# A change to a kernel

A Trainium2 kernel in raw Bass. Each change is traced through the code before it is run; then its result is given, and at the end why.

## The inputs

The reference program's inputs, by name, type and shape:

~~~text
x: float32 [2, 256, 256]
fside_BxSxS_0: float32 [2, 256, 256]
ctx_1024: float32 [2, 4096, 256]
L0_xattn_Wq: float32 [256, 256]
L0_xattn_bq: float32 [256]
L0_xattn_Wk: float32 [256, 256]
L0_xattn_bk: float32 [256]
L0_xattn_Wv: float32 [256, 256]
L0_xattn_bv: float32 [256]
L0_xattn_Wp: float32 [256, 256]
L0_xattn_bp: float32 [256]
L0_attn_q_w: float32 [256, 256]
L0_attn_q_b: float32 [256]
L0_attn_k_w: float32 [256, 256]
L0_attn_k_b: float32 [256]
L0_attn_v_w: float32 [256, 256]
L0_attn_v_b: float32 [256]
L0_attn_o_w: float32 [256, 256]
L0_attn_o_b: float32 [256]
L0_ffn_w1s: float32 [256, 1024]
L0_ffn_w2s: float32 [256, 1024]
L0_ffn_w3s: float32 [1024, 256]
L0_ffn_W1: float32 [8, 256, 1024]
L0_ffn_W2: float32 [8, 256, 1024]
L0_ffn_W3: float32 [8, 1024, 256]
L0_ffn_Wg: float32 [256, 8]
L1_xattn_w_q: float32 [256, 256]
L1_xattn_b_q: float32 [256]
L1_xattn_w_k: float32 [256, 256]
L1_xattn_b_k: float32 [256]
L1_xattn_w_v: float32 [256, 256]
L1_xattn_b_v: float32 [256]
L1_xattn_w_o: float32 [256, 256]
L1_xattn_b_o: float32 [256]
L1_attn_Wqkv: float32 [768, 256]
L1_attn_bqkv: float32 [768]
L1_attn_Wout: float32 [256, 256]
L1_attn_bout: float32 [256]
L1_attn_Wimp: float32 [1, 256]
L1_attn_bimp: float32 [1]
L1_attn_Walpha: float32 [16, 256]
L1_attn_balpha: float32 [16]
L1_attn_spike_threshold: float32 []
L1_attn_log_k: float32 [16]
L1_attn_qk_scale: float32 []
L1_ffn_W_r: float32 [256, 256]
L1_ffn_W_k: float32 [256, 256]
L1_ffn_W_v: float32 [256, 256]
L1_ffn_mu_r: float32 [256]
L1_ffn_mu_k: float32 [256]
L2_xattn_Wq: float32 [256, 256]
L2_xattn_bq: float32 [256]
L2_xattn_Aq: float32 [16, 256]
L2_xattn_Bq: float32 [256, 16]
L2_xattn_Wf: float32 [512, 256]
L2_xattn_bf: float32 [512]
L2_xattn_Af: float32 [16, 256]
L2_xattn_Bf: float32 [512, 16]
L2_xattn_Wp: float32 [256, 256]
L2_xattn_bp: float32 [256]
L2_xattn_Ap: float32 [16, 256]
L2_xattn_Bp: float32 [256, 16]
L2_attn_W_in: float32 [256, 1024]
L2_attn_conv_w: float32 [512, 1, 4]
L2_attn_conv_b: float32 [512]
L2_attn_W_x: float32 [512, 33]
L2_attn_W_dt: float32 [512, 1]
L2_attn_b_dt: float32 [512]
L2_attn_A_log: float32 [16]
L2_attn_D: float32 [512]
L2_attn_W_out: float32 [512, 256]
L2_ffn_Wg: float32 [256, 8]
L2_ffn_W1: float32 [8, 256, 1024]
L2_ffn_b1: float32 [8, 1024]
L2_ffn_W2: float32 [8, 1024, 256]
L2_ffn_b2: float32 [8, 256]
L3_xattn_q_w: float32 [256, 256]
L3_xattn_k_w: float32 [256, 256]
L3_xattn_norm_w: float32 [256]
L3_xattn_gate_w: float32 [256, 256]
L3_xattn_gate_b: float32 [256]
L3_attn_Wq: float32 [256, 512]
L3_attn_Wk: float32 [256, 512]
L3_attn_Wv: float32 [256, 512]
L3_attn_Wo: float32 [512, 256]
L3_ffn_Wq: float32 [256, 256]
L3_ffn_Wk_c: float32 [256, 64]
L3_ffn_Wv_c: float32 [256, 64]
L3_ffn_Wk: float32 [64, 256]
L3_ffn_Wv: float32 [64, 256]
L3_ffn_Wo: float32 [256, 256]
L3_ffn_W_shared_in: float32 [256, 1024]
L3_ffn_W_shared_out: float32 [512, 256]
L3_ffn_W1_shared: float32 [256, 1024]
L3_ffn_W2_experts: float32 [8, 512, 256]
L3_ffn_Wg_gate: float32 [256, 2]
L3_ffn_We_gate: float32 [256, 8]
L3_ffn_group_bias: float32 [2]
L3_ffn_expert_bias: float32 [8]
L3_ffn_norm1_w: float32 [256]
L3_ffn_norm2_w: float32 [256]
~~~

## The kernel

This version passes the check below. Parts that the changes do not touch are left out, as marked.

~~~python
from contextlib import ExitStack, contextmanager
import concourse.bass as bass
import numpy as np
from concourse import mybir
F32 = mybir.dt.float32
ACT = mybir.ActivationFunctionType
ALU = mybir.AluOpType
AX = mybir.AxisListType
P = 128
B = 2
T = 256
C = 256
# ... lines 13 to 17 left out
S = 4096
ST = S // P
E = 8
# ... lines 21 to 24 left out
def stage(nc, *names):
    with ExitStack() as es:
        sems = [es.enter_context(nc.semaphore(n)) for n in names]
        nums = [s.num for s in sems]
# ... lines 29 to 31 left out
class Steps:
    def __init__(self, engine, done):
        self.engine, self.done, self.n = engine, done, 0
    def __call__(self, instruction):
        self.n += 1
        instruction.then_inc(self.done, 1)
        self.engine.wait_ge(self.done, self.n)
# ... lines 39 to 73 left out
def normalize(nc, K, X, xn, xnT, eps, rms=False, w=None):
    with pool(nc, f"nrm{nc.next_id()}") as p:
# ... lines 76 to 80 left out
        shift = p.sb("shift", [P, NT])
        sq = p.sb("sq", [P, C])
        psT = p.ps("psT", [P, KC, 512])
        with stage(nc, "dve_step", "var_ready", "sd_ready", "rows_ready", "turned", "stored") as \
                (block, dve_step, var_ready, sd_ready, rows_ready, turned, stored):
            @block.vector
            def _(dve):
# ... lines 88 to 96 left out
                if rms:
                    step(nc.vector.tensor_tensor(shift[:], mv[:, :, 0], mv[:, :, 0], ALU.mult))
                    step(nc.vector.tensor_tensor(shift[:], shift[:], mv[:, :, 1], ALU.add))
                    nc.vector.tensor_scalar(var[:], shift[:], eps, None, ALU.add).then_inc(var_ready, 1)
# ... lines 101 to 127 left out
def gemms(nc, K, jobs, ring=4):
# ... lines 129 to 175 left out
def project_T(W, n_out, xT, evac, engine, cols=NTOK, kc=KC):
    return [(P, cols, [(W[:, k, m * P:(m + 1) * P], xT[:, k, 0:cols]) for k in range(kc)], evac(m), engine)
            for m in range(n_out // P)]
def project_rows(W, n_out, xT, evac, engine, bias=None, tiles=NT, kc=KC, ones=None):
# ... lines 180 to 191 left out
def store_parts(nc, K, jobs, SLOTS=6):
# ... lines 193 to 236 left out
                                            ALU.subtract).then_inc(third_ready, 1)
                for n, (m, w, _, bias, _) in enumerate(jobs):
                    dve.wait_ge(first_ready, n + 1)
                    if n >= 2:
                        dve.wait_ge(third_ready, n - 1)
                    dst, src, first = left[0:m, n % 2, 0:w], banks[0:m, n % RING, 0:w], parts[0:m, n % SLOTS, 0, 0:w]
                    if bias is None:
                        nc.vector.tensor_tensor(dst, src, first, ALU.subtract).then_inc(rest_ready, 1)
                    else:
                        nc.vector.scalar_tensor_tensor(out=dst, in0=src, scalar=bias, in1=first, op0=ALU.add, op1=ALU.subtract).then_inc(rest_ready, 1)
                    if n:
                        third(n - 1)
                third(len(jobs) - 1)
            @block.sync
            def _(sp):
                for n, (m, w, _, _, dst) in enumerate(jobs):
                    sp.wait_ge(third_ready, n + 1)
                    sp.dma_start(dst, parts[0:m, n % SLOTS, :, 0:w]).then_inc(stored[n % SLOTS], 16)
                for i in range(min(SLOTS, len(jobs))):
                    sp.wait_ge(stored[i], 16 * len(range(i, len(jobs), SLOTS)))
def key_pieces(dst, scratch, h, cols):
    return [(dst[i * D:(i + 1) * D], scratch[part, h * D:(h + 1) * D, cols]) for i, part in enumerate(K_PARTS)]
def stack_pieces(dst, scratch, parts, cols=slice(0, NTOK), c=0, chunks=1):
    return [(dst[i * D:(i + 1) * D], scratch[part, :, cols].rearrange("(h c d) n -> c d h n", c=chunks, d=D)[c])
            for i, part in enumerate(parts)]
class LongItem:
    heads = 1
    def __init__(self, n, key_tiles, q, k, v):
        self.n, self.key_tiles, self.q, self.k, self.v = n, key_tiles, q, k, v
        self.full = key_tiles // 8
        self.tail = key_tiles % 8
        self.units = -(-key_tiles // 4)
        self.parts = self.full + (1 if self.tail else 0)
    def maxima(self, s):
        if s < TB * self.full:
            t, c = s // self.full, s % self.full
            q = self.q[:, t * P:(t + 1) * P]
            mms = [(i * 512, q, self.k[:, c * 1024 + i * 512:c * 1024 + (i + 1) * 512]) for i in range(2)]
            return mms, (lambda ps: ps, lambda parts: parts[:, t, c:c + 1])
        w = self.tail * P
        mms = [(t * 512, self.q[:, t * P:(t + 1) * P], self.k[:, self.full * 1024:self.full * 1024 + w]) for t in range(TB)]
        return mms, (lambda ps: ps.rearrange("p (t n) -> p t n", t=TB)[:, :, 0:w], lambda parts: parts[:, :, self.full])
    def tiles(self, s):
        return range(4 * s, min(4 * s + 4, self.key_tiles))
    def scores(self, s):
        return [(i * T, self.k[:, kt * P:(kt + 1) * P], self.q) for i, kt in enumerate(self.tiles(s))]
    def values(self, s):
        return [(i * T, self.v(kt), kt % 4, kt < 4, kt >= self.key_tiles - 4) for i, kt in enumerate(self.tiles(s))]
    def combine(self):
        return [("comb", self.n % 4)]
def long_attention(nc, K, items, outs, scale, key_loads, next_loads, lead=2):
    N, n = len(items), items[0].units
    G = N * n
    COLS = items[0].heads * TB
    PARTS = items[0].parts
    GROUP = 4 // items[0].heads
    R = items[0].q.shape[0]
    SLOTS, NP, MR = 3, 3, 4
    ahead = n + lead
    order = [("max", a) for a in range(min(ahead, G))]
    for g in range(G):
        if g + ahead < G:
            order.append(("max", g + ahead))
        order.append(("score", g))
    place = {unit: i for i, unit in enumerate(order)}
    with pool(nc, f"sta{nc.next_id()}") as p:
        psS = p.ps("psS", [P, SLOTS, 1024])
        psO = p.ps("psO", [P, 2, T])
        psM = p.ps("psM", [P, 512])
        parts = p.sb("parts", [P, COLS, PARTS])
        neg = p.sb("neg", [P, COLS])
        rest = p.sb("rest", [P, COLS])
        split = p.sb("split", [P, MR, COLS, 3], BF16)
        probs = p.sb("probs", [P, NP, 1024])
        OT = p.sb("OT", [P, T])
        num = p.sb("num", [P, 2, T])
        den = p.sb("den", [P, 2, T])
        with stage(nc, "dve_step", "unit_ready", "max_taken", "max_split", "max_turned", "shifted", "probs_ready",
                   "probs_used", "o_copied", "combined", "n_copied", "sums_ready", "sums_read", "inverted", "out_ready",
                   "next_loaded", "keys0", "keys1", "keys2") as \
# ... lines 317 to 324 stand in the diff
                    if i >= 3:
                        sp.wait_ge(unit_ready, place["score", (i - 2) * n - 1] + 1)
                    for dst, src in key_loads(i):
                        sp.dma_start(dst, src).then_inc(keys[i % 3], 16)
                    if i == 2:
                        for dst, src in next_loads:
                            sp.dma_start(dst, src).then_inc(next_loaded, 16)
                sp.wait_ge(next_loaded, 16 * len(next_loads))
            @block.tensor
            def _(pe):
                def free_slot(at):
                    if at >= SLOTS:
                        kind, u = order[at - SLOTS]
                        pe.wait_ge(max_taken if kind == "max" else probs_ready, u + 1)
                def emit(kind, u):
                    at = place[kind, u]
                    free_slot(at)
                    item, s = items[u // n], u % n
                    mms = item.maxima(s)[0] if kind == "max" else item.scores(s)
                    for col, lhsT, rhs in mms:
                        last = nc.tensor.matmul(psS[:, at % SLOTS, col:col + rhs.shape[1]], lhsT, rhs, start=True, stop=True)
                    last.then_inc(unit_ready, 1)
                def maxima(u):
                    if u % n == 0:
                        i = u // n
                        pe.wait_ge(keys[i % 3], 16 * len(key_loads(i)) * (i // 3 + 1))
                    emit("max", u)
                def values(u):
                    pe.wait_ge(probs_ready, u + 1)
                    for col, v, group, first, final in items[u // n].values(u % n):
                        last = nc.tensor.matmul(psO[32 * group:32 * group + 32, 0, :], v, probs[:, u % NP, col:col + T],
                                                start=first, stop=final)
                    last.then_inc(probs_used, 1)
                def combine(h):
                    pe.wait_ge(o_copied, h + 1)
                    for comb, row in items[h].combine():
# ... lines 361 to 383 stand in the diff
                for g in range(G):
                    if g + ahead < G:
# ... lines 386 to 391 stand in the diff
                        if (g - 1) % n == 0 and h:
                            combine(h - 1)
                        values(g - 1)
                    if (g + 1) % n == 0 and (g + 1) // n < N:
# ... lines 396 to 401 stand in the diff
                def take(u):
                    at = place["max", u]
                    dve.wait_ge(unit_ready, at + 1)
                    item = items[u // n]
                    view, into = item.maxima(u % n)[1]
                    src = psS[:, at % SLOTS, :]
                    nc.vector.tensor_reduce(into(parts), view(src), AX.X, ALU.max).then_inc(max_taken, 1)
                    if (u + 1) % n == 0:
                        h = u // n
                        dve.wait_ge(max_taken, u + 1)
                        if h >= MR:
                            dve.wait_ge(max_turned, h - MR + 1)
                        m = split[:, h % MR, :, :]
                        step(nc.vector.tensor_reduce(neg[:], parts[:], AX.X, ALU.max, negate=True))
                        step(nc.vector.tensor_copy(m[:, :, 0], neg[:]))
                        step(nc.vector.tensor_tensor(rest[:], neg[:], m[:, :, 0], ALU.subtract))
                        step(nc.vector.tensor_copy(m[:, :, 1], rest[:]))
                        nc.vector.tensor_tensor(m[:, :, 2], rest[:], m[:, :, 1], ALU.subtract).then_inc(max_split, 1)
                def shift(h):
                    dve.wait_ge(max_turned, h + 1)
                    nc.vector.tensor_copy(items[h].q[SHIFT:SHIFT + 3, :], psM[SHIFT:SHIFT + 3, 0:COLS * P]).then_inc(shifted, 1)
                def invert(g):
                    dve.wait_ge(sums_read, g + 1)
                    nc.vector.reciprocal(den[:, g % 2, :], den[:, g % 2, :]).then_inc(inverted, 1)
                for u in range(min(ahead, G)):
                    take(u)
                shift(0)
                for g in range(G):
                    if g + ahead < G:
                        take(g + ahead)
                    if g > n and (g - 2) % n == 0 and (g - 2) // n % GROUP == 0:
                        invert((g - 2) // n // GROUP - 1)
                    if (g + 1) % n == 0 and (g + 1) // n < N:
                        shift((g + 1) // n)
                invert(N // GROUP - 1)
            @block.scalar
            def _(act):
                def copy_o(h):
                    act.wait_ge(probs_used, (h + 1) * n)
# ... lines 441 to 452 stand in the diff
                    h = (g - 1) // n
# ... lines 454 to 459 stand in the diff
                    act.wait_ge(unit_ready, place["score", g] + 1)
# ... lines 461 to 469 stand in the diff
                    gp.wait_ge(inverted, g + 1)
                    nc.gpsimd.tensor_tensor(outs[g], num[:, g % 2, :], den[:, g % 2, :], ALU.mult).then_inc(out_ready, 1)
                gp.wait_ge(out_ready, N // GROUP)
def short_attention(nc, K, q, k, values, outs, scale, mask, HP=2 * D):
    CHUNKS = HP // (2 * D)
    PAIRS = H // 2
    N = B * PAIRS
    GROUP = P // HP // 2
    SLOTS, NP, MR, LEAD = 3, 3, 4, 3
    order = [("max", u) for u in range(LEAD)]
    for u in range(N):
        if u + LEAD < N:
            order.append(("max", u + LEAD))
        order.append(("score", u))
    place = {unit: i for i, unit in enumerate(order)}
    heads = [[(u // PAIRS, u % PAIRS * 2 + j) for j in range(2)] for u in range(N)]
    def products(left, right, masks, u):
        out = []
        for j, (b, h) in enumerate(heads[u]):
            if mask:
                out.append((j * 512, K["ident16"], masks, True, False))
            for t in range(TB):
                for c in range(CHUNKS):
                    out.append((j * 512 + t * T, left(c, b, h)[:, t * P:(t + 1) * P], right(c, b, h), not mask and c == 0,
                                c == CHUNKS - 1 and (not mask or t == TB - 1)))
        return out
    with pool(nc, f"sht{nc.next_id()}") as p:
        psS = p.ps("psS", [P, SLOTS, 1024])
        psO = p.ps("psO", [P, 512])
        psM = p.ps("psM", [P, 512])
        neg = p.sb("neg", [P, 2 * TB])
        rest = p.sb("rest", [P, 2 * TB])
        split = p.sb("split", [P, MR, 2 * TB, 3], BF16)
        probs = p.sb("probs", [P, NP, 1024])
        num = p.sb("num", [P, 2, T])
        den = p.sb("den", [P, 2, T])
        with stage(nc, "dve_step", "unit_ready", "max_taken", "max_split", "max_turned", "shifted", "probs_ready",
                   "probs_used", "n_copied", "sums_ready", "sums_read", "inverted", "out_ready") as \
                (block, dve_step, unit_ready, max_taken, max_split, max_turned, shifted, probs_ready,
                 probs_used, n_copied, sums_ready, sums_read, inverted, out_ready):
            @block.tensor
            def _(pe):
                def emit(kind, u):
                    at = place[kind, u]
                    if at >= SLOTS:
                        before, v = order[at - SLOTS]
                        pe.wait_ge(max_taken if before == "max" else probs_ready, v + 1)
                    for col, lhsT, rhs, first, final in (products(q, k, K["mask16_q"], u) if kind == "max" else products(k, q, K["mask16_k"], u)):
                        last = nc.tensor.matmul(psS[:, at % SLOTS, col:col + rhs.shape[-1]], lhsT, rhs, start=first, stop=final)
                    last.then_inc(unit_ready, 1)
                def turn(u):
                    pe.wait_ge(max_split, u + 1)
                    if u:
                        pe.wait_ge(shifted, u)
                    if (u - 2) // GROUP > 0:
                        pe.wait_ge(sums_read, (u - 2) // GROUP)
                    for c in range(2 * TB):
                        last = nc.tensor.matmul(psM[SHIFT:SHIFT + 3, c * P:(c + 1) * P], split[:, u % MR, c, :], K["ident16"], start=True, stop=True)
                    last.then_inc(max_turned, 1)
                def values_product(u):
                    pe.wait_ge(probs_ready, u + 1)
                    if u % GROUP == 0 and u:
                        pe.wait_ge(n_copied, u // GROUP)
                    for kt in range(TB):
                        for j, (b, h) in enumerate(heads[u]):
                            row = HP * (h % (P // HP))
                            last = nc.tensor.matmul(psO[row:row + HP, 0:T], values(b, h, kt), probs[:, u % NP, j * 512 + kt * T:j * 512 + (kt + 1) * T],
                                                    start=kt == 0, stop=kt == TB - 1)
                    last.then_inc(probs_used, 1)
                def sums(g):
                    pe.wait_ge(n_copied, g + 1)
                    nc.tensor.matmul(psM[:, 0:T], K["sel"][HP], num[:, g % 2, :], start=True, stop=True).then_inc(sums_ready, 1)
                for u in range(LEAD):
                    emit("max", u)
                turn(0)
                for u in range(N):
# ... lines 546 to 554 stand in the diff
                        turn(u + 1)
                if (N - 1) % GROUP == 0:
                    sums((N - 1) // GROUP - 1)
                values_product(N - 1)
                sums(N // GROUP - 1)
            @block.vector
            def _(dve):
                step = Steps(dve, dve_step)
                def take(u):
                    dve.wait_ge(unit_ready, place["max", u] + 1)
                    nc.vector.tensor_reduce(neg[:], psS[:, place["max", u] % SLOTS, :].rearrange("p (i n) -> p i n", n=T),
                                            AX.X, ALU.max, negate=True).then_inc(max_taken, 1)
                    dve.wait_ge(max_taken, u + 1)
                    if u >= MR:
                        dve.wait_ge(max_turned, u - MR + 1)
                    m = split[:, u % MR, :, :]
                    step(nc.vector.tensor_copy(m[:, :, 0], neg[:]))
                    step(nc.vector.tensor_tensor(rest[:], neg[:], m[:, :, 0], ALU.subtract))
                    step(nc.vector.tensor_copy(m[:, :, 1], rest[:]))
                    nc.vector.tensor_tensor(m[:, :, 2], rest[:], m[:, :, 1], ALU.subtract).then_inc(max_split, 1)
                    dve.wait_ge(max_split, u + 1)
                def shift(u):
                    dve.wait_ge(max_turned, u + 1)
                    for j, (b, h) in enumerate(heads[u]):
                        last = nc.vector.tensor_copy(q(0, b, h)[SHIFT:SHIFT + 3, :], psM[SHIFT:SHIFT + 3, j * T:(j + 1) * T])
                    last.then_inc(shifted, 1)
                def invert(g):
                    dve.wait_ge(sums_read, g + 1)
                    nc.vector.reciprocal(den[:, g % 2, :], den[:, g % 2, :]).then_inc(inverted, 1)
                for u in range(LEAD):
                    take(u)
                shift(0)
                inverse = 0
# ... lines 588 to 598 stand in the diff
            def _(act):
                def copy_numerators(g):
                    act.wait_ge(probs_used, (g + 1) * GROUP)
                    if g >= 2:
                        act.wait_ge(out_ready, g - 1)
                    nc.scalar.copy(num[:, g % 2, :], psO[:, 0:T]).then_inc(n_copied, 1)
                def copy_denominators(g):
                    act.wait_ge(sums_ready, g + 1)
                    nc.scalar.copy(den[:, g % 2, :], psM[:, 0:T]).then_inc(sums_read, 1)
                for u in range(N):
# ... lines 609 to 620 stand in the diff
                copy_numerators(N // GROUP - 1)
                copy_denominators(N // GROUP - 1)
            @block.gpsimd
            def _(gp):
                for g in range(N // GROUP):
                    gp.wait_ge(inverted, g + 1)
                    nc.gpsimd.tensor_tensor(outs(g), num[:, g % 2, :], den[:, g % 2, :], ALU.mult).then_inc(out_ready, 1)
                gp.wait_ge(out_ready, N // GROUP)
class Stacks:
    def __init__(self, nc, p, name, chunks=1, rows=PLAIN_ROWS):
        self.nc, self.chunks, self.rows = nc, chunks, rows
        self.scratch = [nc.dram_tensor(f"{name}_{n}_parts", (3, H * D * chunks, NTOK), BF16, kind="Internal").ap() for n in "qk"]
        self.tiles = [[p.sb(f"{n}S{c}", [rows if c == 0 else STACK, H, NTOK], BF16) for c in range(chunks)] for n in "qk"]
    def into(self, which, m):
        return self.scratch[which][:, m * P:(m + 1) * P, :].rearrange("s p n -> p s n")
    def load(self, K, tables=None):
        nc = self.nc
        qS, kS = self.tiles[0][0], self.tiles[1][0]
        pairs = [pair for which, parts in enumerate((Q_PARTS, K_PARTS)) for c in range(self.chunks)
                 for pair in stack_pieces(self.tiles[which][c], self.scratch[which], parts, c=c, chunks=self.chunks)]
        if tables is None:
            pairs += [(qS[SHIFT:], K["zeros_dram"].rearrange("s (h n) -> s h n", h=H)),
                      (kS[SHIFT:], K["ones_dram"].rearrange("s (h n) -> s h n", h=H))]
            load(nc, pairs)
        else:
            m = self.rows - SHIFT
            seqs = [slice(b * T, (b + 1) * T) for b in range(B)]
            load(nc, pairs,
                 [lambda s=s: nc.vector.tensor_copy(qS[SHIFT:, :, s], tables[SHIFT:self.rows, 0:H, :]) for s in seqs]
                 + [lambda s=s: nc.vector.tensor_copy(kS[SHIFT:, :, s], tables[SHIFT:self.rows, H:H + 1, :].to_broadcast([m, H, T])) for s in seqs])
    def attend(self, K, v, attT, scale, mask):
        HP = 2 * D * self.chunks
        per = P // HP
        groups = H // per
        short_attention(self.nc, K,
                        lambda c, b, h: self.tiles[0][c][:, h, b * T:(b + 1) * T], lambda c, b, h: self.tiles[1][c][:, h, b * T:(b + 1) * T],
                        lambda b, h, kt: v[:, b * TB + kt, h * HP:(h + 1) * HP],
                        lambda g: attT[:, g % groups, g // groups * T:(g // groups + 1) * T], scale, mask, HP)
class Weights:
    def __init__(self, nc, p, name, arrays, specs, also=(), vector=None, pool_engine=None):
        self.specs = specs[name]
        n = sum(int(np.prod(shape[1:])) for _, shape in self.specs.values())
        self.tile = p.sb("weights", [P, n])
        cut = [n * i // 4 for i in range(5)]
        load(nc, [(self.tile[:, a:b], arrays[name][:, a:b]) for a, b in zip(cut, cut[1:]) if b > a] + list(also), vector, pool_engine)
    def __getitem__(self, key):
        at, shape = self.specs[key]
        n = int(np.prod(shape[1:]))
        view = self.tile[0:shape[0], at:at + n]
        if len(shape) == 3:
            view = view.rearrange("p (k n) -> p k n", k=shape[1])
        return view
def add_to_residual(nc, K, X, W, attT, kc, bias):
    gemms(nc, K, project_rows(W, C, attT, lambda t: vadd(nc, X[:, t, :], X[:, t, :]), "v",
                           bias=bias, kc=kc, ones=K["ones"][0:1, :]))
def alibi_attention(nc, K, X, arrays, specs):
    with pool(nc, "l0a") as p:
        w = Weights(nc, p, "L0_attn", arrays, specs)
        xn = p.sb("xn", [P, NT, C])
        xnT = p.sb("xnT", [P, KC, NTOK])
        v = p.sb("v", [P, NT, 512])
        attT = p.sb("attT", [P, 4, NTOK])
        tables = p.sb("tables", [ALIBI_ROWS, H + 1, T])
        stacks = Stacks(nc, p, "L0_attn", rows=ALIBI_ROWS)
        load(nc, [(tables[SHIFT:], arrays["alibi"])])
        normalize(nc, K, X, xn, xnT, 1e-5)
        store_parts(nc, K, part_jobs(w["q"], C, xnT, w["bq"], stacks, 0) + part_jobs(w["k"], C, xnT, w["bk"], stacks, 1))
        gemms(nc, K, project_rows(w["v"], 512, xnT, lambda t: scopy(nc, v[:, t, :]), "s", bias=w["bv"], ones=K["ones"][0:1, :]))
        stacks.load(K, tables)
        stacks.attend(K, v, attT, 0.25, True)
        add_to_residual(nc, K, X, w["o"], attT, 4, w["bo"])
ALIBI_ROWS = PLAIN_ROWS + 6
def part_jobs(W, n_out, xT, bias, stacks, which, kc=KC, extra=None):
    return [(P, NTOK, [(W[:, k, m * P:(m + 1) * P], xT[:, k, :]) for k in range(kc)] + ([extra(m)] if extra else []),
             None if bias is None else bias[:, m:m + 1], stacks.into(which, m)) for m in range(n_out // P)]
def turn_all(K, rows, tiles, width, evac, engine):
    return [(P, P * min(4, tiles), [("turn", rows[:, t0 + t, k * P:(k + 1) * P], t * P) for t in range(min(4, tiles))],
             evac(k, t0), engine) for t0 in range(0, tiles, 4) for k in range(width // P)]
def cross_attention(nc, K, X, arrays, specs, name):
    raw = name == "L0_xattn"
# ... lines 701 to 977 left out
def hyperbolic_attention(nc, K, X, arrays, specs):
    NQ = 2 * H
    with pool(nc, "l1a") as p:
# ... lines 981 to 1078 left out
        with pool(nc, "l1c") as p1:
# ... lines 1080 to 1084 left out
            for b in range(B):
# ... lines 1086 to 1130 left out
                with stage(nc, "shifted", "exp_ready", "dve_step") as (block, shifted, exp_ready, dve_step):
                    @block.vector
                    def _(dve):
                        for i in range(4):
                            s = A[:, 4 * i:4 * i + 4, :].rearrange("p h (s n) -> p (h s) n", s=TB)
                            m = top[:, 4 * i:4 * i + 4, :].rearrange("p h s -> p (h s)").unsqueeze(2).to_broadcast([P, 4 * TB, T])
                            nc.vector.tensor_tensor(s, s, m, ALU.subtract).then_inc(shifted, 1)
# ... lines 1138 to 1148 left out
                    def _(act):
                        for i in range(4):
                            act.wait_ge(shifted, i + 1)
# ... lines 1152 to 1231 left out
def state_space(nc, K, X, arrays, specs):
    DI = 2 * C
    CH = DI // P
    NS = 16
    with pool(nc, "l2s") as p:
# ... lines 1237 to 1288 left out
        with pool(nc, "l2t") as p2:
# ... lines 1290 to 1296 left out
            with stage(nc, "spread", "input_ready", "decay_ready", "states_ready", "read_ready", "summed", "dve_step") as \
# ... lines 1298 to 1322 left out
                def _(dve):
                    N = NS * CH
# ... lines 1325 to 1331 left out
                    for i in range(N):
                        s, m = i // CH, i % CH
                        if i + 1 < N:
# ... lines 1335 to 1346 left out
                    dve.wait_ge(summed, N)
# ... lines 1348 to 1353 left out
def expert_choice(nc, K, X, arrays, specs):
    with pool(nc, "l2f") as p:
# ... lines 1356 to 1360 left out
        score = p.sb("score", [P, E, NT])
# ... lines 1362 to 1371 left out
        gemms(nc, K, project_rows(w["gate"], E, xnT, lambda t: (lambda ps, step: nc.scalar.activation(score[:, :, t], ps, ACT.Sigmoid)), "s"))
        gemms(nc, K, [(P, NTOK, [("turn", score[:, e, t:t + 1].to_broadcast([P, P]), t * P) for t in range(NT)], scopy(nc, scores[:, e, :]), "s")
                      for e in range(E)])
        with stage(nc, "dve_step", "counted") as (block, dve_step, counted):
            @block.vector
            def _(dve):
                step = Steps(dve, dve_step)
                for n in range(E * NT):
# ... lines 1380 to 1382 left out
                    nc.vector.tensor_scalar(junk[:, 0, :], scores[:, e, :], score[:, e, t:t + 1], 0.0, ALU.is_gt, ALU.add,
                                            accum_out=over[:, e, t:t + 1]).then_inc(counted, 1)
                    nc.vector.scalar_tensor_tensor(out=junk[:, 1, :], in0=scores[:, e, :], scalar=score[:, e, t:t + 1], in1=w["before"][:, t, :],
# ... lines 1386 to 1397 left out
        flat_score = score[:].rearrange("p e t -> p (e t)")
# ... lines 1399 to 1555 left out
def group_weights(nc, p, logit, gate):
# ... lines 1557 to 1560 left out
    with stage(nc, "dve_step", "shifted", "exp_ready") as (block, dve_step, shifted, exp_ready):
        @block.scalar
        def _(act):
            act.wait_ge(shifted, 2)
# ... lines 1565 to 1567 left out
        def _(dve):
# ... lines 1569 to 1577 left out
            V.tensor_tensor(gp[:], logit[:, :, 0:G], each(gmax[:], G), ALU.subtract).then_inc(shifted, 1)
            step(V.tensor_copy(ep[:], logit[:, :, G:G + E]))
            step(V.tensor_reduce(flat(emax), by_group(ep), AX.X, ALU.max))
            V.tensor_tensor(by_group(ep), by_group(ep), each(flat(emax), EG), ALU.subtract).then_inc(shifted, 1)
# ... lines 1582 to 1618 left out
def build(nc, x, out, arrays, specs, layers=None):
    with pool(nc, "top") as p:
        X = p.sb("X", [P, NT, C])
        const = Weights(nc, p, "consts", arrays, specs)
        K = {k: const[k] for k in specs["consts"]}
        K["sel"] = {32: K["sel32"], 64: K["sel64"]}
# ... lines 1625 to 1678 left out
def constants():
# ... lines 1680 to 1682 left out
    return {
        "ident": np.eye(P, dtype=np.float32),
        "sel32": (i[:, None] == i[None, :] // 32 * 32 + 16).astype(np.float32),
# ... lines 1686 to 1799 left out
        if layers is not None and name not in layers and name != "consts":
# ... lines 1801 to 1825 left out
~~~

## The check

Each version is built for the chip and then run in the instruction-level simulator with its race detector on. The run must end, and the outputs must be finite and agree with the reference within bounds. A version can fail by a data race, a semaphore race, a deadlock, NaN or inf, wrong values, a read of memory that it has not written, or a refusal by the build. The simulator fills memory that was never written with NaN and refuses most reads of bytes that still belong to an earlier tile. The race detector takes semaphore waits and drains, with what follows from them, as order. Queue order serves between TensorE's matmuls and transposes, except in the row-tile case below; on another engine it does not order a compute instruction's write after an earlier compute instruction's read, whatever the distance. It also counts as data races, when nothing orders them, two engines on one PSUM bank and 32-partition quadrant, reads included; two matmuls from different row tiles of one tiling mode into one bank and quadrant; and two Pool instructions in which different Q7 cores both read or both write the same 16 partitions, the cores being counted from each operand's start partition. A wait on an engine's compute instruction covers its earlier compute instructions. Most reads of SBUF or PSUM bytes last written under another tensor's name are refused, padding included.

## Change 1, to the kernel above

~~~diff
--- before.py
+++ after.py
@@ -317,8 +317,6 @@
                 (block, dve_step, unit_ready, max_taken, max_split, max_turned, shifted, probs_ready,
                  probs_used, o_copied, combined, n_copied, sums_ready, sums_read, inverted, out_ready,
                  next_loaded, *keys):
-            def group_of(h):
-                return h // GROUP
             @block.sync
             def _(sp):
                 for i in range(N):
@@ -361,23 +359,18 @@
                         last = nc.tensor.matmul(psO[32 * row:32 * row + 32, 1, :], K[comb], OT[:], start=True, stop=True)
                     last.then_inc(combined, 1)
                     if (h + 1) % GROUP == 0:
-                        g = group_of(h)
-                        pe.wait_ge(n_copied, g + 1)
-                        pe.wait_ge(shifted, min(h + 2, N))
-                        nc.tensor.matmul(psM[:, 0:T], K["sel32"], num[:, g % 2, :], start=True, stop=True).then_inc(sums_ready, 1)
+                        pe.wait_ge(n_copied, (h + 1) // GROUP)
+                def sums(g):
+                    nc.tensor.matmul(psM[:, 0:T], K["sel32"], num[:, g % 2, :], start=True, stop=True).then_inc(sums_ready, 1)
                 def turn(h):
                     pe.wait_ge(max_split, h + 1)
-                    done = group_count(h - 1)
-                    if done:
-                        pe.wait_ge(sums_read, done)
+                    if (h - 1) // GROUP > 0:
+                        pe.wait_ge(sums_read, (h - 1) // GROUP)
                     if h:
                         pe.wait_ge(shifted, h)
                     for c in range(COLS):
                         last = nc.tensor.matmul(psM[SHIFT:SHIFT + 3, c * P:(c + 1) * P], split[:, h % MR, c, :], K["ident16"], start=True, stop=True)
                     last.then_inc(max_turned, 1)
-                def group_count(h):
-                    last_combined = ((h + 1) * n - 2) // n - 1 if h >= 0 else -1
-                    return max(0, (last_combined + 1) // GROUP)
                 for u in range(min(ahead, G)):
                     maxima(u)
                 turn(0)
@@ -386,6 +379,8 @@
                         maxima(g + ahead)
                     if g % n == 0:
                         pe.wait_ge(shifted, g // n + 1)
+                    if g > n and (g - 2) % n == 0 and (g - 2) // n % GROUP == 0:
+                        sums((g - 2) // n // GROUP - 1)
                     emit("score", g)
                     if g >= 1:
                         h = (g - 1) // n
@@ -396,6 +391,7 @@
                         turn((g + 1) // n)
                 values(G - 1)
                 combine(N - 1)
+                sums(N // GROUP - 1)
             @block.vector
             def _(dve):
                 step = Steps(dve, dve_step)
@@ -441,12 +437,12 @@
                     if h:
                         act.wait_ge(combined, h)
                     nc.scalar.copy(OT[:], psO[:, 0, :]).then_inc(o_copied, 1)
-                def copy_sums(h):
-                    g = h // GROUP
-                    act.wait_ge(combined, h + 1)
+                def copy_numerators(g):
+                    act.wait_ge(combined, (g + 1) * GROUP)
                     if g >= 2:
                         act.wait_ge(out_ready, g - 1)
                     nc.scalar.copy(num[:, g % 2, :], psO[:, 1, :]).then_inc(n_copied, 1)
+                def copy_denominators(g):
                     act.wait_ge(sums_ready, g + 1)
                     nc.scalar.copy(den[:, g % 2, :], psM[:, 0:T]).then_inc(sums_read, 1)
                 for g in range(G):
@@ -454,6 +450,8 @@
                     ends = g >= 1 and (g - 1) % n == 0 and h
                     if ends:
                         copy_o(h - 1)
+                    if g > n and (g - 2) % n == 0 and (g - 2) // n % GROUP == 0:
+                        copy_denominators((g - 2) // n // GROUP - 1)
                     if g >= NP:
                         act.wait_ge(probs_used, g - NP + 1)
                     cols = T * len(items[g // n].values(g % n))
@@ -461,9 +459,10 @@
                     nc.scalar.activation(probs[:, g % NP, 0:cols], psS[:, place["score", g] % SLOTS, 0:cols],
                                          ACT.Exp, scale=scale).then_inc(probs_ready, 1)
                     if ends and h % GROUP == 0:
-                        copy_sums(h - 1)
+                        copy_numerators(h // GROUP - 1)
                 copy_o(N - 1)
-                copy_sums(N - 1)
+                copy_numerators(N // GROUP - 1)
+                copy_denominators(N // GROUP - 1)
             @block.gpsimd
             def _(gp):
                 for g in range(N // GROUP):
@@ -546,9 +545,9 @@
                     if u + LEAD < N:
                         emit("max", u + LEAD)
                     pe.wait_ge(shifted, u + 1)
-                    emit("score", u)
                     if u >= 2 and (u - 1) % GROUP == 0:
                         sums((u - 1) // GROUP - 1)
+                    emit("score", u)
                     if u:
                         values_product(u - 1)
                     if u + 1 < N:
@@ -588,11 +587,11 @@
                 for u in range(N):
                     if u + LEAD < N:
                         take(u + LEAD)
+                    if u + 1 < N:
+                        shift(u + 1)
                     if u >= 3 and (u - 2) % GROUP == 0:
                         invert((u - 2) // GROUP - 1)
                         inverse += 1
-                    if u + 1 < N:
-                        shift(u + 1)
                 for g in range(inverse, N // GROUP):
                     invert(g)
             @block.scalar
@@ -609,12 +608,11 @@
                     ends = u >= 2 and (u - 1) % GROUP == 0
                     if ends:
                         copy_numerators((u - 1) // GROUP - 1)
+                        copy_denominators((u - 1) // GROUP - 1)
                     if u >= NP:
                         act.wait_ge(probs_used, u - NP + 1)
                     act.wait_ge(unit_ready, place["score", u] + 1)
                     nc.scalar.activation(probs[:, u % NP, :], psS[:, place["score", u] % SLOTS, :], ACT.Exp, scale=scale).then_inc(probs_ready, 1)
-                    if ends:
-                        copy_denominators((u - 1) // GROUP - 1)
                 if (N - 1) % GROUP == 0:
                     copy_numerators((N - 1) // GROUP - 1)
                     copy_denominators((N - 1) // GROUP - 1)
~~~

### Trace

1. Hunks in order.
   - `group_of` is removed in `long_attention`.
   - `combine` keeps only `pe.wait_ge(n_copied, (h + 1) // GROUP)`. Its wait on `shifted` goes, and the matmul into `psM` becomes `sums(g)`.
   - `turn` waits on `sums_read` for `(h - 1) // GROUP`, and `group_count` goes.
   - The PE loop calls `sums` before the score when `(g - 2) % n == 0`, and once more after the last `combine`.
   - ACT `copy_sums` is split into `copy_numerators` (`psO` to `num`) and `copy_denominators` (`psM` to `den`). The latter is called one trip later, before that trip's Exp.
   - `short_attention`: PE `sums` moves ahead of `emit("score", u)`, DVE `shift(u + 1)` ahead of `invert`, and ACT `copy_denominators` ahead of the Exp.

2. Names. The removed `group_of` and `group_count` are used only in lines that the diff also removes. `sums`, `copy_numerators` and `copy_denominators` are defined before use. The operands are unchanged: `psM[:, 0:T]` is 256 fp32 columns, and `psM` is exactly one 2 KiB bank. No size grows.

3. Long, which trips. Write g = kk·n + 2 with kk a positive multiple of GROUP; that trip handles group kk/GROUP − 1. `combine(kk - 1)` runs at g = kk·n + 1, so its wait on `n_copied` for kk/GROUP stands one trip before `sums`. With GROUP = 4 and n = 8, `combine(3)` is at g = 33 and `sums(0)` at g = 34. `num` is thus written and waited for before the matmul reads it.

4. The removed `shifted` wait: can `sums` overwrite `psM` while DVE still reads it? At g = kk·n PE passes `pe.wait_ge(shifted, g // n + 1)`, which is kk + 1. `turn(kk + 1)` comes at g = (kk+1)n − 1, at or after trip kk·n + 2 if n ≥ 3, and later in the trip than `sums`. So every turn issued so far has been read. At n = 8, g = 34: turns 0 to 4 are issued, and `shifted` reached 5 at g = 32.

5. `turn(h)` over a sum that ACT still reads. Sums issued before trip hn − 1 has ended have kk ≤ h − 1 when n ≥ 3, so their number is `(h - 1) // GROUP`, just the awaited value. For h = 5, GROUP = 4: `sums(0)` at trip 34 and `turn(5)` at trip 39 awaiting 1. DVE's next `shift` waits on `max_turned`, so it also follows ACT's read of the bank.

6. What if n is 2? Then `turn(5)` at trip 9 would await `sums_read` 1, while `sums(0)` stands at trip 10: a deadlock. The old code would have handled that n. The callers that fix `key_tiles` are left out. The printed constants give `ST` = 32 tiles, hence n = 8, and a tail (`key_tiles % 8`) added to those gives more. n = 1 is already excluded, since the old DVE line would call `invert(-1)`. n = 2 needs 5 to 8 key tiles, and nothing printed shows such a call. The risk remains, unproved.

7. Long, do the queues close a cycle? PE trip 33: score 33, then `combine(3)` awaits `o_copied` 4, then `n_copied` 1. ACT trip 33: `copy_o(3)` awaits `probs_used` 32, from `values(31)` at PE trip 32. It then runs Exp 33, then `copy_numerators(0)` awaits `combined` 4, which PE increments before its `n_copied` wait. PE trip 34: the max's slot needs `probs_ready` for score 32; then `sums(0)`, score 34. ACT trip 34: `copy_denominators(0)` awaits `sums_ready` 1, which PE issues before score 34. DVE trip 34: `take`, then `invert(0)` awaits `sums_read` 1. Score 34's slot needs the max taken at DVE trip 33. No cycle arises.

8. `psO` is also one bank holding both halves. Could `values` write half 0 while ACT reads half 1 for `num`? `combine` still blocks on `n_copied` before `values(g - 1)` in that trip. This closes the PSUM conflict that the split could have opened.

9. `num` and `den` reuse. `copy_numerators(g)` awaits `out_ready` g − 1 for g ≥ 2, that is, the Pool multiply of group g − 2. That multiply follows `inverted`, hence `sums_read`, hence the `sums` matmul. `copy_denominators(g)` comes later on ACT, so the same wait covers `den[:, g % 2]`.

10. Long, the end. `sums(N // GROUP - 1)` follows `combine(N - 1)`, which awaited `n_copied` N // GROUP. The previous sum's ACT read: `turn(N - GROUP + 1)` awaited it, provided GROUP ≥ 2. `COLS * P` must fit 512 columns, so heads ≤ 2 and GROUP ≥ 2. ACT's last copies follow in the order PE needs.

11. Short, GROUP = 2 (HP = 32), N = 16. PE trip 3: max 6, `shifted` 4, `sums(0)` awaits `n_copied` 1, score 3, `values(2)`, `turn(4)` awaits `sums_read` 1. ACT trip 3: `copy_numerators(0)` awaits `probs_used` 2 (`values(1)`, PE trip 2), then `copy_denominators(0)` awaits `sums_ready` 1. PE posts that without needing Exp 3. The move on PE is necessary for the move on ACT, and both are made.

12. Short, GROUP = 1 (HP = 64), middle trip u = 6: PE `sums(4)` awaits `n_copied` 5. ACT `copy_numerators(4)` awaits `out_ready` 3, so `invert(2)` at DVE trip 5, now behind `shift(6)`. Does that reorder tie a knot? `shift(6)` awaits `turn(6)` in PE trip 5, which awaits `sums_read` 4. ACT does `copy_denominators(3)` in trip 5, from `sums(3)` earlier in PE trip 5. That `copy_numerators(3)` needs `out_ready` 2, from DVE trip 4's `invert(1)`. The chain runs strictly back to earlier trips.

13. Short, `psM` order. Before `sums` in trip u PE awaited `shifted` u + 1, and the only turns issued are 0 to u; so all DVE reads are done. `turn(u + 1)` awaits `sums_read` (u − 1)//GROUP, precisely the sums issued through trip u. At GROUP = 1, u = 2: `sums(0)`, then `turn(3)` awaits 1.

14. Short, the end. GROUP = 1: trip 15 issues `sums(13)` and no turn follows. After the loop `sums(14)` awaits only `n_copied` 15. ACT's `copy_denominators(13)` stands before `copy_numerators(14)` on its queue, and a wait on an engine's compute instruction covers its earlier compute instructions. The Trainium skill's PSUM page calls the ACT queue strict FIFO. `sums(15)` likewise follows `copy_denominators(14)` through `n_copied` 16. With GROUP = 2, `sums(6)` is at trip 15 and `sums(7)` awaits `n_copied` 8.

15. Remaining DVE order. `invert` now follows `shift`; they touch `den` and `q`/`psM`, which do not overlap. The later `inverse` loop still covers groups not yet inverted. Pool's multiply sees the same values.

16. Weighing. No fault is shown in the printed lines for n ≥ 3. The riskiest access is the moved `sums` write of `psM` in `long_attention`, closed by `pe.wait_ge(shifted, g // n + 1)` before it and the `sums_read` wait in `turn` after it. The only live doubt is an unseen caller with n = 2, which would deadlock. The forecast is a pass.

Verdict before the run: it passes the check (chance of passing: 84 in 100).

### Result

The version passed the check.

## Why change 1 passed

A near version failed with a data race:

~~~text
PsumBankConflict: PSUM bank conflict (core 0): Activation READ(sta936_psO) and the earlier PE WRITE(sta936_psO) both use PSUM bank 6, partitions 0-31, and nothing orders them: the earlier instruction is PE instruction #481 and engine Activation is only synchronized with PE instructions through #480.
Prior Instruction I-1609 :  PE Matmult wait:S[probs_ready]>=37 out=[dt.float32@sta936_psO_set:[[512, 32], [1, 256]]] in=[dt.float32@sta936_probs_set:[[3072, 128], [1, 256]], dt.float32@L0_xattn_V_set+128:[[17408, 128], [1, 32]]] start_tensor_calc=True stop_tensor_calc=False tile_size=(128, 32) tile_position=(0, 0) 
[cut]
~~~

From that version to this one:

~~~diff
--- before.py
+++ after.py
@@ -359,6 +359,7 @@
                         last = nc.tensor.matmul(psO[32 * row:32 * row + 32, 1, :], K[comb], OT[:], start=True, stop=True)
                     last.then_inc(combined, 1)
+                    if (h + 1) % GROUP == 0:
+                        pe.wait_ge(n_copied, (h + 1) // GROUP)
                 def sums(g):
-                    pe.wait_ge(n_copied, g + 1)
                     nc.tensor.matmul(psM[:, 0:T], K["sel32"], num[:, g % 2, :], start=True, stop=True).then_inc(sums_ready, 1)
                 def turn(h):
@@ -587,9 +588,9 @@
                     if u + LEAD < N:
                         take(u + LEAD)
+                    if u + 1 < N:
+                        shift(u + 1)
                     if u >= 3 and (u - 2) % GROUP == 0:
                         invert((u - 2) // GROUP - 1)
                         inverse += 1
-                    if u + 1 < N:
-                        shift(u + 1)
                 for g in range(inverse, N // GROUP):
                     invert(g)
~~~

The weakest place is `psO`. With `[P, 2, T]` it is 2 × 256 × 4 = 2048 bytes, one PSUM bank, so `values` writing half 0 meets the ACT read of half 1 in `copy_numerators`. PE runs `combine(h - 1)` and then `values(g - 1)` in the same trip. In this version `combine` ends, at a group's last head, with `pe.wait_ge(n_copied, (h + 1) // GROUP)`, so `values` cannot start until ACT has copied the numerators.

The near version made that wait only inside `sums`, a trip later, after `values`. Its message names a PE matmul on `psO`, `wait:S[probs_ready]>=37`, which is `values(36)`. It starts a sum on partitions 0-31, so it is an item's first unit. That fits 36 = 4 · 9: GROUP 4 and n = 9 are likely, and the ACT read is likely `copy_numerators(0)` after `combine(3)`. ACT is ordered only through PE #480, just before #481.

The rule comes from the check and the message, which count unordered accesses by two engines to one bank and quadrant. The Trainium skill's PSUM page agrees that such accesses collide even at disjoint columns. The moved DVE `shift` touches `psM`, not `psO`.

On a chip. No chip run of this version is shown, and a pass in the simulator leaves that open.

The trace in hindsight. The forecast was right. Step 8 decided it: `combine` blocks on `n_copied` before `values(g - 1)`, which is just what the near version lacked. One sentence of step 11 is false: the move of `sums` on PE is not necessary for the move on ACT. Score 3 takes the slot of max 5, so `emit("score", 3)` waits on `max_taken` 6 and not on Exp 3, and `sums(0)` placed after it would still be issued while ACT waits in `copy_denominators(0)`. The other steps hold. Step 6's doubt, a caller with n = 2 deadlocking, is settled for the built kernel by the pass; such a caller was not run. Step 7 worked with n = 8, which the trace took from `ST`; the near message likely points to n = 9 for the attention it names, and the same order holds there. Steps 11, 12 and 14 rest on N = 16, whose H is left out, though the 512-column `v` with HP = 32 gives it.

To carry over. When a fused copy-and-reduce step is split over trips, list the waits that go with it and keep the one that holds the producing engine off every part of the PSUM bank being read, before its next write there.
